# A change to a kernel

A Trainium2 kernel in raw Bass for eight cores. Each change is traced through the code before it is run; then its result is given, and at the end why.

## The kernel

This version passes the check below. Parts that the changes do not touch are left out, as marked.

~~~python
from contextlib import ExitStack
import numpy as np
import concourse.bass as bass
from concourse import mybir
F32 = mybir.dt.float32
F16 = mybir.dt.float16
BF16 = mybir.dt.bfloat16
U32 = mybir.dt.uint32
ALU = mybir.AluOpType
ACT = mybir.ActivationFunctionType
X_AXIS = mybir.AxisListType.X
CORES = 8
P = 128
N, D = 256, 128
T = N // P
# ... lines 16 to 24 left out
W_SCALE = 64.0
# ... lines 26 to 30 left out
RING = 4
class Steps:
    def __init__(self, sem):
        self.sem, self.n = sem, 0
    def inc(self, ins):
        ins.then_inc(self.sem, 1)
        self.n += 1
    def link(self, eng, ins):
        ins.then_inc(self.sem, 1)
        self.n += 1
# ... lines 41 to 47 stand in the diff
        st.inc(ins)
    dve.wait_ge(st.sem, st.n)
    for t in range(T):
# ... lines 51 to 56 stand in the diff
        nc.vector.tensor_scalar(k.xn[:, t, :], k.x[:, t, :], k.mv[:, t, 0:1], k.std[:, t:t + 1],
                                ALU.subtract, ALU.mult).then_inc(k.ln_xn, 1)
    for p in prep:
        p.vector(dve)
def ln_std(nc, k, act, i):
    act.wait_ge(k.ln_var, i + 1)
    nc.scalar.activation(k.std[:, :], k.mv[:, :, 1], ACT.Sqrt, bias=k.ln_eps[:, 0:1]).then_inc(k.ln_std, 1)
def warm_up(nc, k, products, bank=5):
    for _ in range(products):
        nc.tensor.matmul(k.ps[:, bank, :], k.shift_zeros[:, 0:P], k.shift_zeros[:, :], start=True, stop=True)
def ln_tensor(nc, k, pe, i, prep=(), after=None):
# ... lines 68 to 73 left out
    for t in range(T):
        pe.wait_ge(k.ln_xn, T * i + t + 1)
        nc.tensor.transpose(k.ps[:, 7, t * P:(t + 1) * P], k.xn[:, t, :], k.ident).then_inc(k.ln_tp, 1)
    if WARM_TURNED[i]:
        warm_up(nc, k, WARM_TURNED[i])
def ln_scalar(nc, k, act, i, prep=()):
# ... lines 80 to 83 left out
    act.wait_ge(k.ln_tp, T * (i + 1))
    nc.scalar.activation(k.xnT[:, :], k.ps[:, 7, 0:N], ACT.Copy).then_inc(k.ln_T, 1)
# ... lines 86 to 92 stand in the diff
        self.pieces = []
        for tag in ("l0f", "l1f", "l2f", "l3f"):
            cols = k.d[tag + "_up"].shape[1]
            for a in range(0, cols, PIECE):
                self.pieces.append((tag, a, min(PIECE, cols - a), k.up_at[tag] + a))
        self.first = {tag: [p[0] for p in self.pieces].index(tag) for tag in ("l0f", "l1f", "l2f", "l3f")}
    def whole(self, nc, sp, name, dst, src):
        sp.dma_start(dst[:, :], src).then_inc(self.s[name], 16)
    def piece(self, nc, sp, p):
        tag, a, n, _ = self.pieces[p]
# ... lines 103 to 116 stand in the diff
        _, _, n, at = self.pieces[p]
        pool.wait_ge(self.s_hi, p + 1)
        for part in range(parts):
            a, b = n * part // parts, n * (part + 1) // parts
# ... lines 121 to 134 stand in the diff
        for name, dst in (("l0f_aux", k.aux["l0f"]), ("l0f_dn", k.dn["l0f"]), ("l2x", k.w["l2x"])):
            self.whole(nc, sp, name, dst, d[name])
# ... lines 137 to 141 left out
        for name, dst in (("gating", k.gating), ("l2m", k.w["l2m"]), ("l3x", k.w["l3x"]), ("l1f_dn", k.dn["l1f"])):
# ... lines 143 to 151 left out
        sp.wait_ge(attentions[2].done, 1)
        attentions[3].place_keys(nc, sp)
def mlstm(nc, k, prep):
    NH, HD = 4, 32
    W3 = N + P
    SCALE = float(1.0 / np.sqrt(HD))
# ... lines 158 to 163 stand in the diff
    cT = [k.P32[:, i, 512:512 + W3] for i in range(2)]
# ... lines 165 to 178 stand in the diff
    out = k.ps[:, 4, 0:T * NH * (HD + 1)].rearrange("p (t h e) -> p t h e", t=T, h=NH)
    def tensor(pe):
        pe.wait_ge(k.s_fill, 1)
        warm_up(nc, k, WARM_UP)
        pe.wait_ge(L.s["early"], 16)
        pe.wait_ge(L.s["ctx"], 16)
        for t in range(T):
            ins = nc.tensor.transpose(k.ps[:, 5, t * P:(t + 1) * P], k.ctx[:, t, :], k.ident)
        ins.then_inc(s_ctp, 1)
        ln_tensor(nc, k, pe, 0)
        pe.wait_ge(s_wkv, 1)
        pe.wait_ge(s_ctx, 1)
        gates = k.ps[0:36, 6, 0:N]
        nc.tensor.matmul(gates, wg[:, 1, :], k.ctxT[:, :], start=True, stop=False)
        pe.wait_ge(k.ln_T, 1)
        nc.tensor.matmul(gates, wg[:, 0, :], k.xnT[:, :], start=False, stop=True).then_inc(s_g, 1)
        def scores(r):
# ... lines 196 to 198 left out
            nc.tensor.matmul(st[:, N:W3], k.ctxT[hs, P:N], k.xnT[hs, P:N], start=True, stop=True).then_inc(s_st, 1)
        def mask(r):
# ... lines 201 to 209 stand in the diff
            nc.tensor.matmul(out[:, 0, r, :], c[:, 0:P], Vm[:, 0, r, :], start=True, stop=True)
            nc.tensor.matmul(out[:, 1, r, :], c[:, P:N], Vm[:, 0, r, :], start=True, stop=False)
            nc.tensor.matmul(out[:, 1, r, :], c[:, N:W3], Vm[:, 1, r, :], start=False, stop=True).then_inc(s_o, 1)
        def turn(i, src):
# ... lines 214 to 216 left out
            ins.then_inc(s_tp, 1)
# ... lines 218 to 220 left out
        pe.wait_ge(s_mask, 1)
        for r in (0, 1, 3):
            mask(r)
        pe.wait_ge(s_a, 1)
        mask(2)
        turn(0, a_)
        pe.wait_ge(L.s["first_rows"], 16)
        pe.wait_ge(s_ntop, 1)
        log_decay(0)
# ... lines 230 to 244 stand in the diff
        act.wait_ge(s_ctp, 1)
        nc.scalar.activation(k.ctxT[:, :], k.ps[:, 5, 0:N], ACT.Copy).then_inc(s_ctx, 1)
        ln_scalar(nc, k, act, 0)
        nc.scalar.preload_act_table_set("natural_log_exp_and_others")
# ... lines 249 to 256 stand in the diff
        for r in range(NH):
            act.wait_ge(s_lg, r + 1)
            if r >= 2:
                act.wait_ge(s_c, r - 1)
# ... lines 261 to 279 stand in the diff
        ln_vector(nc, k, dve, 0)
        dve.wait_ge(L.s["early"], 16)
        nc.vector.tensor_tensor(wg[:, 1], wg[:, 1], wg[:, 2], ALU.add).then_inc(s_wkv, 1)
        nc.vector.memset(zero, 0.0)
        nc.vector.tensor_copy(k.identb[:, :], k.ident)
        dve.wait_ge(L.s["consts"], 16)
        dve.wait_ge(L.s["first"], 16)
        nc.vector.tensor_copy(k.cmask[:, :], k.mask).then_inc(s_mask, 1)
        nc.vector.tensor_scalar(rms, k.rms_w, 1.0, float(np.sqrt(HD)), ALU.add, ALU.mult)
        dve.wait_ge(s_g, 1)
        st.link(dve, nc.vector.tensor_scalar(f_min, k.ps[f_row, 6, 0:N], k.gate_b[f_row, 1:2], None, ALU.add))
        nc.vector.scalar_tensor_tensor(e1, f_min, -1.0, f_min, ALU.mult, ALU.min).then_inc(s_abs, 1)
        st.link(dve, nc.vector.tensor_scalar(f_min, f_min, 0.0, None, ALU.min))
        dve.wait_ge(s_soft, 1)
        st.link(dve, nc.vector.tensor_tensor(lf, f_min, soft, ALU.subtract))
        st.link(dve, nc.vector.tensor_tensor_scan(cs, lf, zero, 0.0, ALU.add, ALU.add))
        nc.vector.scalar_tensor_tensor(a_, k.ps[i_row, 6, 0:N], k.gate_b[i_row, 0:1], cs, ALU.add, ALU.subtract).then_inc(s_a, 1)
# ... lines 297 to 302 stand in the diff
        nc.vector.tensor_copy(k.small[:, 0:half], cols_psum[:, 0:half]).then_inc(s_cols, 1)
        dve.wait_ge(s_tp, 2)
        nc.vector.tensor_copy(k.small[:, half:2 * half], cols_psum[:, half:2 * half])
        for r in range(NH):
            dve.wait_ge(s_st, r + 1)
            dve.wait_ge(s_d, r + 1)
            if r >= 2:
# ... lines 310 to 326 stand in the diff
        st.link(dve, nc.vector.scalar_tensor_tensor(k.x[:, :, :], k.attn[:, :, :], k.tanh_g[:, 0:1], k.x[:, :, :], ALU.mult, ALU.add))
    return dict(tensor=tensor, scalar=scalar, gpsimd=pool, vector=vector)
class Feed:
    def __init__(self, nc, k, tag, ln, E, K, kind, router, bias=None, guard=None):
        self.nc, self.k, self.tag, self.ln, self.E, self.K, self.kind = nc, k, tag, ln, E, K, kind
        self.router, self.bias, self.guard = router, bias, guard
        self.s_xh, self.s_xl, self.s_logits, self.s_arg, self.s_exp, self.s_G = k.feed_sems
        self.at = ("l0f", "l1f", "l2f", "l3f").index(tag) + 1
        E, K = self.E, self.K
        cut = lambda at, n: k.misc[:, at:at + T * n].rearrange("p (t e) -> p t e", t=T)
        self.pick, self.left = cut(0, E + 8), cut(96, E + 8)
        self.raw, self.ex, self.mask, self.pm = [cut(192 + 64 * i, E) for i in range(4)]
        self.top, self.one = cut(448, 8), k.misc[:, 464:464 + T]
        self.logits = k.ps[:, 7, N:N + T * E].rearrange("p (t e) -> p t e", t=T)
    def inputs_scalar(self, act, prep=()):
        nc, k = self.nc, self.k
# ... lines 343 to 352 stand in the diff
    def logits_tensor(self, pe, ready, count):
        nc, k = self.nc, self.k
        pe.wait_ge(ready, count)
        for t in range(T):
            ins = nc.tensor.matmul(self.logits[:, t, :], k.xnT[:, t * P:(t + 1) * P], self.router, start=True, stop=True)
# ... lines 358 to 364 stand in the diff
    def pads_vector(self, dve):
        self.nc.vector.memset(self.pick[:, :, self.E:], BIG)
    def pick_vector(self, dve):
        nc, st, E, K = self.nc, self.k.dve_steps, self.E, self.K
        logits = self.pick[:, :, 0:E]
        dve.wait_ge(self.s_logits, self.at)
        if self.kind == "sigmoid":
            nc.vector.tensor_copy(self.raw, self.logits).then_inc(self.s_arg, 1)
        if self.bias is None:
            st.link(dve, nc.vector.tensor_copy(logits, self.logits))
        else:
            st.link(dve, nc.vector.tensor_tensor(logits, self.logits, self.bias.unsqueeze(1).to_broadcast([P, T, E]), ALU.add))
# ... lines 377 to 383 stand in the diff
            ins = nc.vector.match_replace(self.left[:, t, 0:E + 8 - K], self.top[:, t, :], self.pick[:, t, 0:E + 8 - K], -BIG)
        st.link(dve, ins)
        st.link(dve, nc.vector.tensor_tensor(self.mask, logits, self.left[:, :, 0:E], ALU.not_equal))
    def weigh_vector(self, dve, midway=None, scale=1.0):
        nc, k, st, E = self.nc, self.k, self.k.dve_steps, self.E
# ... lines 389 to 394 stand in the diff
        if self.kind == "softmax_all":
            nc.vector.tensor_tensor(pm, ex, self.mask, ALU.mult)
# ... lines 397 to 407 left out
        nc.vector.scalar_tensor_tensor(k.G[:, :, 0:E], pm, scale, by_token, ALU.mult, ALU.mult).then_inc(self.s_G, 1)
        dve.wait_ge(self.s_G, self.at)
    def up(self, pe, out, col):
        nc, k = self.nc, self.k
        at = k.up_at[self.tag] + col
# ... lines 413 to 419 stand in the diff
    f = Feed(nc, k, tag, ln, E, 2, "softmax_top", router)
    H = [k.P32[:, i, :].rearrange("p (f n) -> p f n", f=NF) for i in range(R)]
# ... lines 422 to 428 left out
    s_up, s_act, s_xb, s_R, s_var, s_rs, s_gtp, s_gT, s_beta = [k.sem(f"{tag}_{n}") for n in (
        "up", "hidden", "residual", "summed", "var", "rstd", "gates_tp", "gates_T", "beta")]
    s_dn, k.l0f_var = k.l0f_downs, s_var
    bank = lambda e, b: k.ps[:, b, 0:N]
    down = lambda e: k.ps[:, 4 + e % R, 0:N].rearrange("p (t d) -> p t d", t=T)
    def tensor(pe):
# ... lines 435 to 450 left out
        for e in range(E + 1):
# ... lines 452 to 457 left out
            if e == 2:
                pe.wait_ge(f.s_G, f.at)
# ... lines 460 to 462 left out
            if e == 3:
                pe.wait_ge(s_gT, 1)
                for t in range(T):
                    ins = nc.tensor.matmul(k.ps[:, 7, t * P:(t + 1) * P], gT[:, t * P:(t + 1) * P], beta[0:E, :], start=True, stop=True)
                ins.then_inc(s_beta, 1)
# ... lines 468 to 474 stand in the diff
                act.wait_ge(s_dn, e - R + 1)
            for b in range(NF):
                i = e * NF + b
                act.wait_ge(s_up, i + 1)
                nc.scalar.activation(H[e % R][:, b, :], k.ps[:, b, 0:N], ACT.Gelu, bias=b1[:, i:i + 1],
                                     scale=1.0 / W_SCALE).then_inc(s_act, 1)
                if i % 2:
                    L.make_hi(nc, act, 4 + i // 8, i // 2 % 4, 4)
            if e == 2:
                act.wait_ge(s_gtp, 1)
                nc.scalar.activation(gT, k.ps[0:E, 6, 0:N], ACT.Copy).then_inc(s_gT, 1)
        nc.scalar.preload_act_table_set("sqrt_and_others")
    def pool(pool):
        pool.wait_ge(L.s["l0f_aux"], 16)
        pool.wait_ge(k.ln_xn, T * (ln + 1))
        def residual(e):
            if e >= 2:
                pool.wait_ge(s_R, e - 1)
            nc.gpsimd.tensor_tensor(xb[e % 2], k.xn[:, :, :], b2[:, e * D:(e + 1) * D].unsqueeze(1).to_broadcast([P, T, D]),
                                    ALU.add).then_inc(s_xb, 1)
        residual(0)
        residual(1)
        for e in range(E):
            pool.wait_ge(s_var, e + 1)
# ... lines 499 to 513 stand in the diff
            nc.vector.tensor_tensor(Rs[e % 2], down(e), xb[e % 2], ALU.add).then_inc(s_R, 1)
            dve.wait_ge(s_R, e + 1)
# ... lines 516 to 521 left out
            nc.vector.tensor_scalar(frs[e % 2], fmv[e % 2][:, :, 1], 1e-6, None, ALU.add).then_inc(s_var, 1)
# ... lines 523 to 545 left out
    return dict(tensor=tensor, scalar=scalar, gpsimd=pool, vector=vector)
class Gated:
    LAGS = {"swiglu": (5, 4, 4), "gelu": (3, 2, 1), "relu2": (4, 4, 4)}
    def __init__(self, nc, k, tag, kind, gi, units, shared, feed, b1=None, b2=None, make=(), ln=None, src=None, done=None):
        self.done = done
        self.nc, self.k, self.tag, self.kind, self.gi, self.f = nc, k, tag, kind, gi, feed
        self.units, self.shared, self.b1, self.b2, self.make, self.ln, self.src = units, shared, b1, b2, make, ln, src
        self.ring = 2 if kind == "swiglu" else 4
# ... lines 554 to 558 left out
        self.at = ("l1f", "l2f", "l3f").index(tag) + 1
        flat = k.P32[:, :, :].rearrange("p a b -> p (a b)")
# ... lines 561 to 569 left out
        return sum(1 for v in range(u) if v not in self.shared)
# ... lines 571 to 580 left out
    def tensor(self, pe):
        nc, k, f, L, U = self.nc, self.k, self.f, self.k.loads, len(self.units)
# ... lines 583 to 633 left out
        k.loads.need(pe, self.tag, (max(b for _, bs in banks for b in bs) + 1) * P - 1)
# ... lines 635 to 639 left out
        for bank, blocks in banks:
# ... lines 641 to 652 left out
    def scalar(self, act):
# ... lines 654 to 656 left out
        for s in self.steps():
            if s < U:
                bank, n = self.banks(s)[0][0], self.cols(s)
# ... lines 660 to 683 left out
        for _, p in self.make:
# ... lines 685 to 712 left out
    def split_gates(self, dve):
        nc, k, st, E = self.nc, self.k, self.k.dve_steps, self.f.E
        G, hi, lo = k.G[:, :, 0:E], k.G2[:, :, 0:E], k.G2[:, :, 32:32 + E]
        st.link(dve, nc.vector.tensor_copy(hi, G))
        nc.vector.tensor_tensor(lo, G, hi, ALU.subtract).then_inc(self.s_parts, 1)
    def vector(self, dve):
        nc, k, f, st, U = self.nc, self.k, self.f, self.k.dve_steps, len(self.units)
        f.pick_vector(dve)
        early = 0
        if self.kind != "gelu":
# ... lines 723 to 726 left out
            early = 3
# ... lines 728 to 748 left out
def gated_stage(nc, k, ln, g, prep=()):
    def tensor(pe):
        ln_tensor(nc, k, pe, ln, prep)
        g.tensor(pe)
    def scalar(act):
        g.f.inputs_scalar(act, prep)
        g.scalar(act)
    def pool(pool):
        g.pool(pool)
    def vector(dve):
        ln_vector(nc, k, dve, ln, prep)
        g.f.pads_vector(dve)
        g.f.inputs_vector(dve)
        g.vector(dve)
    return dict(tensor=tensor, scalar=scalar, gpsimd=pool, vector=vector)
def values_psum(k, a, bank, t):
    return k.ps[:, bank, t * P:t * P + NHEAD * a.dv].rearrange("p (h e) -> p h e", e=a.dv)
def values_copy(nc, k, a, bank):
    for t in range(T):
# ... lines 768 to 775 stand in the diff
        nc, k, a = self.nc, self.k, self.a
        pe.wait_ge(k.loads.s[a.in_sem], 16)
        if self.groups:
            for g, out in self.groups:
                ins = nc.tensor.matmul(out, a.w["k"][:, g * P:(g + 1) * P], k.ctxT[:, :], start=True, stop=True)
        else:
            for t in range(T):
                out = k.ps[:, self.bank, t * P:(t + 1) * P]
                ins = nc.tensor.matmul(out, k.ctxT[:, t * P:(t + 1) * P], a.w["v"], start=True, stop=a.bias_v is None)
                if a.bias_v is not None:
                    ins = nc.tensor.matmul(out, k.ones[0:1, :], a.bias_v[0:1, :], start=False, stop=True)
# ... lines 787 to 793 stand in the diff
            if self.part:
                act.wait_ge(self.s_packed, 1)
# ... lines 796 to 803 left out
        ins.then_inc(self.s_hi, 1)
    def vector(self, dve):
# ... lines 806 to 812 stand in the diff
            hi = k.hi[:, 4 + g % 2, :]
            if a.bias is None:
                ins = nc.vector.scalar_tensor_tensor(a.K[:, g, :], hi, a.sign_k, kk, ALU.mult, ALU.add)
            else:
                ins = nc.vector.scalar_tensor_tensor(a.K[:, g, :], kk, a.bias[:, 4 + g:5 + g], hi, ALU.add, ALU.add)
        ins.then_inc(self.s_packed, 1)
class ContextChoice:
    def __init__(self, nc, k, a, biased, banks):
        self.nc, self.k, self.a, self.biased, self.banks = nc, k, a, biased, banks
        self.s_p, self.s_hi = k.sem("choice_projected"), k.sem("choice_hi")
        self.kv = k.ps[:, banks[1], 0:T * 16].rearrange("p (t e) -> p t e", t=T)
    def tensor(self, pe):
        nc, k, a = self.nc, self.k, self.a
        pe.wait_ge(k.loads.s[a.in_sem], 16)
        for t in range(T):
            nc.tensor.matmul(self.kv[:, t, :], k.ctxT[:, t * P:(t + 1) * P], a.w["kv"], start=True, stop=True)
        nc.tensor.matmul(k.ps[:, self.banks[0], 0:N], a.w["full"], k.ctxT[:, :], start=True, stop=True).then_inc(self.s_p, 1)
# ... lines 830 to 833 left out
    def scalar(self, act):
        nc, k = self.nc, self.k
        act.wait_ge(k.s_fill, 3)
        act.wait_ge(self.s_p, 1)
        for part in (0, 2):
            nc.scalar.activation(self.spread(part), self.keys(), ACT.Copy)
        nc.scalar.activation(k.Vc[:, :, 0, :], self.kv[:, :, 8:16], ACT.Copy).then_inc(self.s_hi, 1)
        nc.scalar.activation(k.choice[:, :], k.ps[:, self.banks[0], 0:N], ACT.Copy).then_inc(self.s_hi, 1)
    def vector(self, dve):
        nc, k = self.nc, self.k
        dve.wait_ge(self.s_hi, 1)
        nc.vector.tensor_tensor(self.spread(1), self.keys(), self.spread(0), ALU.subtract)
        nc.vector.tensor_tensor(k.Vc[:, :, 1, :], self.kv[:, :, 8:16], k.Vc[:, :, 0, :], ALU.subtract)
        for a in self.biased:
            dve.wait_ge(k.loads.s[a.in_sem], 16)
            nc.vector.tensor_scalar(a.signed[:, 0:4], a.bias[:, 0:4], a.sign_q, None, ALU.mult)
            nc.vector.tensor_scalar(a.signed[:, 4:8], a.bias[:, 4:8], a.sign_k, k.shift_rows, ALU.mult, ALU.add).then_inc(a.s_sb, 1)
class Attention:
# ... lines 852 to 854 left out
    def __init__(self, nc, k, n, tag, ln, kd, dv, scale, w, K, V, in_sem, keys, bias=None, bias_v=None, done=None):
        self.done, self.after = done, None
        self.nc, self.k, self.n, self.tag, self.ln, self.kd, self.dv, self.scale = nc, k, n, tag, ln, kd, dv, scale
# ... lines 858 to 882 left out
        self.attn = k.attn[:, :, 0:NHEAD * dv].rearrange("p t (h e) -> p t h e", h=NHEAD)
# ... lines 884 to 907 left out
        ins = nc.tensor.matmul(self.q_psum(g), self.w["q"][:, g * P:(g + 1) * P], k.xnT[:, :], start=True, stop=True)
# ... lines 909 to 962 left out
        at = 2 * (g % 2)
# ... lines 964 to 1096 left out
        nc, k, st = self.nc, self.k, self.k.dve_steps
# ... lines 1098 to 1113 left out
        nc, k, st, dv = self.nc, self.k, self.k.dve_steps, self.dv
# ... lines 1115 to 1139 left out
        ins = nc.vector.tensor_tensor(self.attn, self.O[:, :, :, 0:dv], self.rs.unsqueeze(3).to_broadcast([P, T, NHEAD, dv]), ALU.mult)
# ... lines 1141 to 1185 left out
    def choice_vector(self, dve):
        nc, k, st = self.nc, self.k, self.k.dve_steps
        top = k.small[:, 64:80].rearrange("p (t j) -> p t j", t=T)
# ... lines 1189 to 1202 left out
def attention_stage(nc, k, a, add, prep=(), pieces=(), after=None):
    def tensor(pe):
        ln_tensor(nc, k, pe, a.ln, prep, after)
        a.tensor(pe)
    def scalar(act):
        ln_scalar(nc, k, act, a.ln, prep)
        a.scalar(act)
# ... lines 1210 to 1214 left out
    def vector(dve):
        ln_vector(nc, k, dve, a.ln, prep)
        a.vector(dve)
        k.dve_steps.link(dve, nc.vector.scalar_tensor_tensor(k.x[:, :, :], k.attn[:, :, :], k.tanh_g[:, add:add + 1], k.x[:, :, :],
                                                             ALU.mult, ALU.add))
    return dict(tensor=tensor, scalar=scalar, gpsimd=pool, vector=vector)
def projected_attention_stage(nc, k, a, add, w_out, later, prep=()):
    s_at = a.done
    s_tp, s_T, s_o = [k.sem(f"{a.tag}_{n}") for n in ("attn_tp", "attn_T", "projected")]
    def tensor(pe):
        ln_tensor(nc, k, pe, a.ln, prep)
        a.tensor(pe)
        warm_up(nc, k, WARM_OUT[0])
        pe.wait_ge(s_at, 1)
        for t in range(T):
            ins = nc.tensor.transpose(k.ps[:, 0, t * P:(t + 1) * P], k.attn[:, t, :], k.ident)
        ins.then_inc(s_tp, 1)
        warm_up(nc, k, WARM_OUT[1])
        pe.wait_ge(s_T, 1)
        for t in range(T):
            ins = nc.tensor.matmul(k.ps[:, 1, t * P:(t + 1) * P], k.attnT[:, t * P:(t + 1) * P], w_out, start=True, stop=True)
        ins.then_inc(s_o, 1)
    def scalar(act):
        ln_scalar(nc, k, act, a.ln, prep)
        a.scalar(act)
        act.wait_ge(s_tp, 1)
        nc.scalar.activation(k.attnT[:, :], k.ps[:, 0, 0:N], ACT.Copy).then_inc(s_T, 1)
# ... lines 1242 to 1244 left out
    def vector(dve):
        ln_vector(nc, k, dve, a.ln, prep)
        a.vector(dve)
        dve.wait_ge(s_o, 1)
        k.dve_steps.link(dve, nc.vector.scalar_tensor_tensor(k.x[:, :, :], k.ps[:, 1, 0:N].rearrange("p (t d) -> p t d", t=T),
                                                             k.tanh_g[:, add:add + 1], k.x[:, :, :], ALU.mult, ALU.add))
    return dict(tensor=tensor, scalar=scalar, gpsimd=pool, vector=vector)
class Latent:
    def __init__(self, nc, k, a, w_out, b_out):
        self.nc, self.k, self.a, self.w_out, self.b_out = nc, k, a, w_out, b_out
        self.s_at = a.done
        self.s_tp, self.s_T, self.s_o, self.s_out = [k.sem(f"{a.tag}_{n}") for n in ("attn_tp", "attn_T", "projected", "tokens_T")]
        self.rows = NHEAD * a.dv
def latent_stage(nc, k, lat, g, prep=()):
    a, rows = lat.a, lat.rows
    def tensor(pe):
        ln_tensor(nc, k, pe, a.ln, prep)
        a.tensor(pe)
        warm_up(nc, k, WARM_OUT[0])
        pe.wait_ge(lat.s_at, 1)
        for t in range(T):
            ins = nc.tensor.transpose(k.ps[0:rows, 0, t * P:(t + 1) * P], k.attn[:, t, 0:rows], k.ident)
        ins.then_inc(lat.s_tp, 1)
        warm_up(nc, k, WARM_OUT[1])
        pe.wait_ge(lat.s_T, 1)
        nc.tensor.matmul(k.ps[:, 1, 0:N], lat.w_out[0:rows, :], k.attnT[0:rows, :], start=True, stop=True).then_inc(lat.s_o, 1)
        g.tensor(pe)
    def scalar(act):
        ln_scalar(nc, k, act, a.ln, prep)
        a.scalar(act)
        act.wait_ge(lat.s_tp, 1)
        nc.scalar.activation(k.attnT[0:rows, :], k.ps[0:rows, 0, 0:N], ACT.Copy).then_inc(lat.s_T, 1)
        act.wait_ge(lat.s_o, 1)
        nc.scalar.activation(k.xh[:, :], k.ps[:, 1, 0:N], ACT.Identity, bias=lat.b_out).then_inc(g.f.s_xh, 1)
        nc.scalar.activation(k.xnT[:, :], k.ps[:, 1, 0:N], ACT.Identity, bias=lat.b_out).then_inc(lat.s_out, 1)
        g.scalar(act)
    def pool(pool):
        g.pool(pool)
    def vector(dve):
        ln_vector(nc, k, dve, a.ln, prep)
        a.vector(dve)
        g.f.pads_vector(dve)
        dve.wait_ge(lat.s_out, 1)
# ... lines 1288 to 1294 stand in the diff
L1X = dict(q=512, k=512, v=D, router=32, router_b=32)
L2X = dict(q=512, kv=16, full=D, out=D)
# ... lines 1297 to 1300 left out
    out, at = {}, 0
# ... lines 1302 to 1305 left out
def program(nc, d, out):
    with ExitStack() as ctx:
        k = Ctx()
        k.d = d
        def sb(name, shape, dt=F32):
            return ctx.enter_context(nc.sbuf_tensor(name, shape, dt))
        k.sem = lambda name: ctx.enter_context(nc.semaphore(name))
        k.x, k.xn, k.ctx, k.attn = [sb(n, [P, T, D]) for n in ("x", "xn", "ctx", "attn")]
# ... lines 1314 to 1316 left out
        k.early = sb("early", [P, sum(EARLY.values())])
# ... lines 1318 to 1327 stand in the diff
        packs = dict(l1x=L1X, l2x=L2X, l2m=L2M, l3x=L3X)
        k.w = {n: sb("w_" + n, [P, sum(spec.values())]) for n, spec in packs.items()}
# ... lines 1330 to 1332 left out
        k.w_hi, k.w_lo = [sb(n, [P, cols["l0f"][0] + cols["l1f"][0]], F16) for n in ("w_hi", "w_lo")]
        downs = sb("w_down", [P, cols["l0f"][1] + cols["l1f"][1]])
        k.up_at, k.dn, at = {}, {}, [0, 0]
# ... lines 1336 to 1338 left out
        at = [0, 0]
# ... lines 1340 to 1342 left out
        k.ring = sb("ring", [P, RING, PIECE])
# ... lines 1344 to 1350 left out
        k.PH_f32, k.PL_f32 = [b[:, :, :].rearrange("p a b -> p (a b)").bitcast(F32) for b in (k.PH, k.PL)]
        V4 = k.PH_f32[:, 4 * N:8 * N].rearrange("p (t h e) -> p t h e", t=T, h=NHEAD)
        k.signed = sb("signed", [P, 16])
        k.G, k.G2 = sb("G", [P, T, 32]), sb("G2", [P, T, 64], F16)
        k.GT2, k.GTf = sb("GT2", [P, N], F16), sb("GTf", [8, N])
# ... lines 1356 to 1362 stand in the diff
        k.l0f_downs, k.s_done, k.s_stored = k.sem("l0f_down"), k.sem("x_done"), k.sem("stored")
        k.dve_steps, k.act_steps = Steps(k.sem("dve_steps")), Steps(k.sem("act_steps"))
        k.feed_sems = [k.sem("feed_" + n) for n in ("x_hi", "x_lo", "logits", "exp_arg", "exp", "gates")]
        k.gated_sems = [k.sem("gated_" + n) for n in ("gate_parts", "gates_tp", "gates_T")]
        k.attention_sems = [k.sem("att_" + n) for n in ("proj", "proj_hi", "packed", "max_scores", "maxima", "shifts", "turned",
# ... lines 1368 to 1371 left out
        att = [Attention(nc, k, 0, "l1x", 2, 8, 8, float(1 / np.sqrt(8.0)), w["l1x"], context_keys, V8, "l1x", "ctx"),
               Attention(nc, k, 1, "l2x", 4, 8, 8, float(1 / np.sqrt(8.0)), w["l2x"], None, V1, "l2x", "chosen", done=k.sem("l2x_attn")),
               Attention(nc, k, 2, "l2m", 5, 4, 4, 0.5, w["l2m"], own_keys, V4, "l2m", "own", bias=w["l2m"]["bias"],
                         bias_v=w["l2m"]["bias_v"], done=k.sem("l2m_attn")),
               Attention(nc, k, 3, "l3x", 6, 8, 8, float(1 / np.sqrt(128.0)), w["l3x"], context_keys, V8, "l3x", "ctx", bias=w["l3x"]["bias"],
                         bias_v=w["l3x"]["bias_v"])]
        att[3].after = att[0]
# ... lines 1379 to 1382 left out
        gated = [Gated(nc, k, "l1f", "swiglu", 3, pairs(0, 36), (0, 1), feed[0], ln=3,
                       make=list(zip((4, 6, 8, 10, 12, 13, 14, 15, 16), range(l1 + 4, len(k.loads.pieces))))),
# ... lines 1385 to 1393 stand in the diff
                  latent_stage(nc, k, latent, gated[1], late[2:3]), attention_stage(nc, k, att[3], 6), gated_stage(nc, k, 7, gated[2])]
        with nc.Block() as block:
            @block.sync
            def _(sp):
                k.loads.sync(nc, sp, att)
                for t in range(T):
                    sp.wait_ge(k.s_done, t + 1)
                    sp.dma_start(out[t * P:(t + 1) * P, :], k.x[:, t, :]).then_inc(k.s_stored, 16)
                sp.wait_ge(k.s_stored, 16 * T)
            @block.tensor
            def _(pe):
# ... lines 1405 to 1407 left out
            def _(act):
# ... lines 1409 to 1411 left out
            def _(dve):
                for stage in stages:
# ... lines 1414 to 1420 stand in the diff
                nc.gpsimd.memset(k.mhalf[:, :], -0.5)
                nc.gpsimd.memset(k.Kc[:, :, :].rearrange("p t n -> p (t n)").bitcast(F32), 0.0)
# ... lines 1423 to 1426 left out
                nc.gpsimd.memset(Vm[:, :, :, 32:33], 1.0).then_inc(k.s_fill, 1)
                pool.wait_ge(k.s_fill, 2)
                nc.gpsimd.memset(k.Kc[:, :, :].rearrange("p t (j r) -> p (t j) r", r=BLK)[:, :, 0:2], SHIFT)
                nc.gpsimd.memset(k.KZ[:, :, :, :].rearrange("p g j n -> p (g j n)").bitcast(F32), 0.0).then_inc(k.s_fill, 1)
                for stage in stages:
                    stage["gpsimd"](pool)
def joined(spec, parts):
    a = np.zeros((P, sum(spec.values())), np.float32)
    at = 0
    for name, width in spec.items():
        part = parts[name]
# ... lines 1438 to 1440 left out
def layouts(i):
# ... lines 1442 to 1453 left out
    gate_w, gate_b = np.zeros((P, 3, 36), np.float32), np.zeros((P, 2), np.float32)
# ... lines 1455 to 1459 left out
    head_row = np.zeros((4, 4, P), np.float32)
    head_row[np.arange(4), np.arange(4)] = 1.0
    row = np.arange(P) % BLK
# ... lines 1463 to 1471 stand in the diff
    o["consts"] = joined(CONSTS, dict(
# ... lines 1473 to 1476 left out
    for part in range(2):
        one_hot[32 * part + np.arange(32), np.arange(32)] = 1.0
    o["gating"] = np.concatenate([one_hot.reshape(P, -1), np.eye(P, dtype=np.float16)], 1)
    first = lambda a: f(a).transpose(1, 0, 2).reshape(D, -1)
# ... lines 1481 to 1522 left out
~~~

## The check

Each version is built for the chip and then run in the instruction-level simulator with its race detector on. The run must end, and the outputs must be finite and agree with the reference within bounds. A version can fail by a data race, a semaphore race, a deadlock, NaN or inf, wrong values, a read of memory that it has not written, or a refusal by the build. The simulator fills memory that was never written with NaN and refuses most reads of bytes that still belong to an earlier tile.

## Change 1, to the kernel above

~~~diff
--- before.py
+++ after.py
@@ -41,7 +41,7 @@
         eng.wait_ge(self.sem, self.n)
 class Ctx:
     pass
-def ln_vector(nc, k, dve, i, prep=()):
+def ln_vector(nc, k, dve, i, prep=(), packs=()):
     st = k.dve_steps
     for t in range(T):
         ins = nc.vector.bn_stats(k.stats[:, t, :], k.x[:, t, :])
@@ -51,6 +51,8 @@
         ins = nc.vector.bn_aggr(k.mv[:, t, :], k.stats[:, t, :])
     ins.then_inc(k.ln_var, 1)
     dve.wait_ge(k.ln_var, i + 1)
+    for p in packs:
+        p.vector(dve)
     dve.wait_ge(k.ln_std, i + 1)
     st.link(dve, nc.vector.reciprocal(k.std[:, :], k.std[:, :]))
     for t in range(T):
@@ -86,7 +88,7 @@
 class Loads:
     def __init__(self, nc, k):
         self.k = k
-        self.s = {n: k.sem("in_" + n) for n in ("x", "early", "ctx", "first", "first_rows", "consts", "l0f_aux", "l0f_dn", "l1x", "l1f_dn", "gating", "l2x",
+        self.s = {n: k.sem("in_" + n) for n in ("tanh_in", "x", "early", "ctx", "first", "first_rows", "consts", "l0f_aux", "l0f_dn", "l1x", "l1f_dn", "gating", "l2x",
                                                 "l2m", "l3x", "l2f_dn", "l3f_dn")}
         self.s_piece = [k.sem(f"in_piece{i}") for i in range(RING)]
         self.s_hi, self.s_lo = k.sem("piece_hi"), k.sem("piece_lo")
@@ -103,14 +105,15 @@
         if p >= RING:
             sp.wait_ge(self.s_lo, p - RING + 1)
         sp.dma_start(self.k.ring[:, p % RING, 0:n], self.k.d[tag + "_up"][:, a:a + n]).then_inc(self.s_piece[p % RING], 16)
-    def make_hi(self, nc, act, p, part=0, parts=1):
+    def make_hi(self, nc, act, p, part=0, parts=1, scale=True):
         _, _, n, at = self.pieces[p]
         if part == 0:
             act.wait_ge(self.s_piece[p % RING], 16 * (p // RING + 1))
         a, b = n * part // parts, n * (part + 1) // parts
         piece = self.k.ring[:, p % RING, a:b]
-        nc.scalar.activation(self.k.w_hi[:, at + a:at + b], piece, ACT.Copy, scale=W_SCALE)
-        ins = nc.scalar.activation(piece, piece, ACT.Copy, scale=W_SCALE)
+        ins = nc.scalar.activation(self.k.w_hi[:, at + a:at + b], piece, ACT.Copy, scale=W_SCALE)
+        if scale:
+            ins = nc.scalar.activation(piece, piece, ACT.Copy, scale=W_SCALE)
         if part == parts - 1:
             ins.then_inc(self.s_hi, 1)
     def make_lo(self, nc, pool, p, parts=1):
@@ -121,14 +124,23 @@
             ins = nc.gpsimd.tensor_tensor(self.k.w_lo[:, at + a:at + b], self.k.ring[:, p % RING, a:b], self.k.w_hi[:, at + a:at + b],
                                           ALU.subtract)
         ins.then_inc(self.s_lo, 1)
+    def scale_lo(self, nc, dve, p):
+        _, _, n, at = self.pieces[p]
+        dve.wait_ge(self.s_hi, p + 1)
+        nc.vector.scalar_tensor_tensor(self.k.w_lo[:, at:at + n], self.k.ring[:, p % RING, 0:n], W_SCALE, self.k.w_hi[:, at:at + n],
+                                       ALU.mult, ALU.subtract).then_inc(self.s_lo, 1)
     def need(self, pe, tag, col):
         pe.wait_ge(self.s_lo, self.first[tag] + col // PIECE + 1)
     def sync(self, nc, sp, attentions):
         k, d = self.k, self.k.d
+        self.whole(nc, sp, "tanh_in", k.tanh_in, d["tanh_in"])
         sp.dma_start(k.x[:, :, :], d["x"].rearrange("(t p) d -> p t d", p=P)).then_inc(self.s["x"], 16)
         self.whole(nc, sp, "early", k.early, d["early"])
         sp.dma_start(k.ctx[:, :, :], d["ctx"].rearrange("(t p) d -> p t d", p=P)).then_inc(self.s["ctx"], 16)
-        for name, dst in (("first", k.first), ("first_rows", k.first_rows), ("consts", k.consts), ("l1x", k.w["l1x"])):
+        self.whole(nc, sp, "first", k.first, d["first"])
+        sp.wait_ge(k.s_eps, 1)
+        sp.dma_start(k.first_rows[0:4, :], d["first_rows"]).then_inc(self.s["first_rows"], 16)
+        for name, dst in (("consts", k.consts), ("l1x", k.w["l1x"])):
             self.whole(nc, sp, name, dst, d[name])
         for p in range(RING):
             self.piece(nc, sp, p)
@@ -158,6 +170,7 @@
     i_row, f_row = slice(0, NH), slice(32, 32 + NH)
     f_min, soft, lf, cs, a_, top, m_, em = [k.PL_f32[0:NH, n * N:(n + 1) * N] for n in range(8)]
     e1, ntop, zero = [k.PH_f32[0:NH, n * N:(n + 1) * N] for n in range(3)]
+    rows = k.PH_f32[:, N:2 * N]
     wg = k.gate_w.rearrange("p (c n) -> p c n", c=3)
     wide = k.P32[:, 0, :]
     dT = [k.P32[:, i, 0:W3] for i in range(2)]
@@ -165,14 +178,15 @@
     Vm = k.P32[:, 2, 0:T * NH * (HD + 1)].rearrange("p (t h e) -> p t h e", t=T, h=NH)
     sq = k.P32[:, 3, 0:N].rearrange("p (t e) -> p t e", t=T)
     rms = k.P32[:, 3, N:N + D]
+    squares = sq.rearrange("p t (h e) -> p t h e", h=NH)
     cols = k.small[:, 0:4 * NH].rearrange("p (i t r) -> p i t r", i=2, t=T)
     aT, emT = cols[:, 0], cols[:, 1]
     n_ = k.small[:, 16:16 + T * NH].rearrange("p (t h) -> p t h", t=T)
     ss = k.small[:, 32:32 + T * NH]
-    s_ctp, s_ctx, s_wkv, s_mask, s_g, s_a, s_abs, s_soft, s_top, s_em, s_ntop, s_tp, s_cols, s_v, s_st, s_lg, s_d, s_c, s_o, s_ss, s_rs = [
+    s_ctp, s_ctx, s_wkv, s_mask, s_g, s_a, s_abs, s_soft, s_top, s_em, s_ntop, s_tp, s_cols, s_v, s_st, s_lg, s_d, s_c, s_o, s_n, s_sq, s_ss, s_rs = [
         k.sem("l0x_" + n) for n in ("ctx_tp", "ctxT", "kv_gates", "mask", "gates", "a", "abs_f", "softplus", "m", "exp_m", "neg_top",
                                     "gate_tp", "gate_cols", "values", "scores", "logdecay", "decay", "weighted", "out",
-                                    "squares", "rstd")]
+                                    "norm", "squares", "square_sums", "rstd")]
     L = k.loads
     lg_bank = lambda r: k.ps[:, 4 + r, :]
     cols_psum = k.ps[:, 0, 400:400 + 4 * NH]
@@ -201,9 +215,9 @@
             nc.tensor.matmul(lg_bank(r)[:, 0:W3], k.identb[:, :], k.cmask[:, :], start=True, stop=False, skip_group_check=True)
         def log_decay(r):
             lg = lg_bank(r)
-            sel = k.head_row[0:NH, r * P:(r + 1) * P]
-            nc.tensor.matmul(lg[:, 0:N], sel, ntop, start=False, stop=False, skip_group_check=True)
-            nc.tensor.matmul(lg[:, N:W3], sel, ntop[:, P:N], start=False, stop=True, skip_group_check=True).then_inc(s_lg, 1)
+            sel = k.head_row[:, r * P:(r + 1) * P]
+            nc.tensor.matmul(lg[:, 0:N], sel, rows, start=False, stop=False, skip_group_check=True)
+            nc.tensor.matmul(lg[:, N:W3], sel, rows[:, P:N], start=False, stop=True, skip_group_check=True).then_inc(s_lg, 1)
         def weigh(r):
             pe.wait_ge(s_c, r + 1)
             c = cT[r % 2]
@@ -230,15 +244,19 @@
         pe.wait_ge(s_em, 1)
         pe.wait_ge(s_cols, 1)
         turn(1, em)
-        log_decay(1)
+        for r in range(1, NH):
+            log_decay(r)
         pe.wait_ge(s_v, 1)
         for r in range(NH):
             weigh(r)
-            if r + 2 < NH:
-                log_decay(r + 2)
-        prep.tensor(pe)
+            if r:
+                warm_up(nc, k, 1, 4 + r)
+        for p in prep:
+            p.tensor(pe)
     def scalar(act):
         st = k.act_steps
+        act.wait_ge(L.s["tanh_in"], 16)
+        nc.scalar.activation(k.tanh_g[:, :], k.tanh_in[:, :], ACT.Tanh).then_inc(k.s_tanh, 1)
         nc.scalar.preload_act_table_set("sqrt_and_others")
         act.wait_ge(k.s_eps, 1)
         ln_std(nc, k, act, 0)
@@ -249,8 +267,8 @@
         act.wait_ge(s_abs, 1)
         st.link(act, nc.scalar.activation(e1, e1, ACT.Exp))
         nc.scalar.activation(soft, e1, ACT.Ln, bias=1.0).then_inc(s_soft, 1)
-        nc.scalar.preload_act_table_set("exp_and_others")
-        nc.scalar.activation(k.tanh_g[:, :], k.g_all, ACT.Tanh).then_inc(k.s_tanh, 1)
+        L.make_hi(nc, act, 0)
+        L.make_hi(nc, act, 1, scale=False)
         act.wait_ge(s_top, 1)
         nc.scalar.activation(em, m_, ACT.Exp, scale=-1.0).then_inc(s_em, 1)
         act.wait_ge(s_cols, 1)
@@ -261,19 +279,22 @@
             lg = lg_bank(r)
             nc.scalar.activation(dT[r % 2][:, 0:N], lg[:, 0:N], ACT.Exp, bias=aT[:, 0, r:r + 1])
             nc.scalar.activation(dT[r % 2][:, N:W3], lg[:, N:W3], ACT.Exp, bias=aT[:, 1, r:r + 1]).then_inc(s_d, 1)
-            if r:
-                L.make_hi(nc, act, r - 1)
-        L.make_hi(nc, act, NH - 1)
         nc.scalar.preload_act_table_set("sqrt_and_others")
+        L.make_hi(nc, act, 2, scale=False)
+        act.wait_ge(s_n, 1)
+        nc.scalar.activation(squares, out[:, :, :, 0:HD], ACT.Square).then_inc(s_sq, 1)
+        L.make_hi(nc, act, 3, 0, 2, scale=False)
+        act.wait_ge(s_ss, 1)
+        nc.scalar.activation(ss, ss, ACT.Sqrt).then_inc(s_rs, 1)
+        L.make_hi(nc, act, 3, 1, 2, scale=False)
         act.wait_ge(L.s["consts"], 16)
-        prep.scalar(act)
+        for p in prep:
+            p.scalar(act)
     def pool(pool):
         pool.wait_ge(L.s["ctx"], 16)
         nc.gpsimd.tensor_copy(Vm[:, :, :, 0:HD], k.ctx[:, :, :].rearrange("p t (h e) -> p t h e", h=NH)).then_inc(s_v, 1)
-        for p in range(2):
-            L.make_lo(nc, pool, p)
-        pool.wait_ge(s_ss, 1)
-        nc.gpsimd.tensor_tensor(ss, ss, k.mhalf[:, 0:T * NH], ALU.pow).then_inc(s_rs, 1)
+        pool.wait_ge(s_lg, 1)
+        L.make_lo(nc, pool, 0)
     def vector(dve):
         st = k.dve_steps
         dve.wait_ge(L.s["x"], 16)
@@ -297,6 +318,7 @@
         dve.wait_ge(s_a, 1)
         st.link(dve, nc.vector.tensor_tensor_scan(top, a_, a_, -3e38, ALU.max, ALU.max))
         nc.vector.tensor_tensor(m_, cs, top, ALU.add).then_inc(s_top, 1)
+        dve.wait_ge(k.s_fill, 1)
         nc.vector.tensor_scalar(ntop, top, -1.0, None, ALU.mult).then_inc(s_ntop, 1)
         half = 2 * NH
         dve.wait_ge(s_tp, 1)
@@ -310,17 +332,19 @@
                 dve.wait_ge(s_o, r - 1)
             nc.vector.scalar_tensor_tensor(cT[r % 2], k.ps[:, r, 0:W3], SCALE, dT[r % 2], ALU.mult, ALU.mult).then_inc(s_c, 1)
         dve.wait_ge(s_o, NH)
-        st.link(dve, nc.vector.tensor_tensor(n_, out[:, :, :, HD], emT, ALU.max))
+        summed = out[:, :, :, 0:HD]
+        at = k.attn[:, :, :].rearrange("p t (h e) -> p t h e", h=NH)
+        flat = n_.rearrange("p t h -> p (t h)")
+        nc.vector.tensor_tensor(n_, out[:, :, :, HD], emT, ALU.max).then_inc(s_n, 1)
+        dve.wait_ge(s_n, 1)
         st.link(dve, nc.vector.tensor_scalar(n_, n_, 1e-6, None, ALU.add))
-        st.link(dve, nc.vector.reciprocal(n_, n_))
-        at = k.attn[:, :, :].rearrange("p t (h e) -> p t h e", h=NH)
-        st.link(dve, nc.vector.tensor_tensor(at, out[:, :, :, 0:HD], n_.unsqueeze(3).to_broadcast([P, T, NH, HD]), ALU.mult))
-        st.link(dve, nc.vector.tensor_tensor(sq, k.attn[:, :, :], k.attn[:, :, :], ALU.mult))
+        nc.vector.scalar_tensor_tensor(flat, flat, HD * 1e-6, flat, ALU.mult, ALU.mult)
+        dve.wait_ge(s_sq, 1)
         st.link(dve, nc.vector.tensor_reduce(ss, sq.rearrange("p t (h e) -> p (t h) e", e=HD), X_AXIS, ALU.add))
-        nc.vector.tensor_scalar(ss, ss, HD * 1e-6, None, ALU.add).then_inc(s_ss, 1)
-        st.link(dve, nc.vector.tensor_tensor(k.attn[:, :, :], k.attn[:, :, :], rms.unsqueeze(1).to_broadcast([P, T, D]), ALU.mult))
-        prep.vector(dve)
+        nc.vector.tensor_tensor(ss, ss, flat, ALU.add).then_inc(s_ss, 1)
+        nc.vector.tensor_tensor(at, summed, rms.rearrange("p (h e) -> p h e", h=NH).unsqueeze(1).to_broadcast([P, T, NH, HD]), ALU.mult)
         dve.wait_ge(s_rs, 1)
+        st.link(dve, nc.vector.reciprocal(ss, ss))
         r4 = ss.rearrange("p (t h) -> p t h", h=NH).unsqueeze(3).to_broadcast([P, T, NH, HD])
         st.link(dve, nc.vector.tensor_tensor(at, at, r4, ALU.mult))
         dve.wait_ge(k.s_tanh, 1)
@@ -343,10 +367,13 @@
         for p in prep:
             p.scalar(act)
         ln_std(nc, k, act, self.ln)
+        self.turned_scalar(act)
+    def turned_scalar(self, act):
+        nc, k = self.nc, self.k
         act.wait_ge(k.ln_tp, T * (self.ln + 1))
         nc.scalar.activation(k.xh[:, :], k.ps[:, 7, 0:N], ACT.Copy).then_inc(self.s_xh, 1)
         nc.scalar.activation(k.xnT[:, :], k.ps[:, 7, 0:N], ACT.Copy).then_inc(k.ln_T, 1)
-        nc.scalar.preload_act_table_set("exp_and_others")
+        nc.scalar.preload_act_table_set("gelu_and_others" if self.kind == "softmax_top" else "exp_and_others")
     def inputs_vector(self, dve):
         dve.wait_ge(self.k.ln_T, self.ln + 1)
         self.nc.vector.tensor_tensor(self.k.xl[:, :], self.k.xnT[:, :], self.k.xh[:, :], ALU.subtract).then_inc(self.s_xl, 1)
@@ -358,7 +385,9 @@
         ins.then_inc(self.s_logits, 1)
     def exp_scalar(self, act):
         act.wait_ge(self.s_arg, self.at)
-        if self.kind == "sigmoid":
+        if self.kind == "softmax_top":
+            self.nc.scalar.activation(self.ex, self.ex, ACT.Tanh).then_inc(self.s_exp, 1)
+        elif self.kind == "sigmoid":
             self.nc.scalar.activation(self.ex, self.raw, ACT.Exp, scale=-1.0).then_inc(self.s_exp, 1)
         else:
             self.nc.scalar.activation(self.ex, self.ex, ACT.Exp).then_inc(self.s_exp, 1)
@@ -377,7 +406,12 @@
         for t in range(T):
             ins = nc.vector.max(self.top[:, t, :], logits[:, t, :])
         st.link(dve, ins)
-        if self.kind != "sigmoid":
+        if self.kind == "softmax_top":
+            nc.vector.tensor_tensor(self.one, self.top[:, :, 0], self.top[:, :, 1], ALU.subtract)
+            st.link(dve, nc.vector.tensor_tensor(self.ex, logits, self.top[:, :, 0:1].to_broadcast([P, T, E]), ALU.subtract))
+            nc.vector.scalar_tensor_tensor(self.ex, self.one.unsqueeze(2).to_broadcast([P, T, E]), 0.5, self.ex,
+                                           ALU.mult, ALU.add).then_inc(self.s_arg, 1)
+        elif self.kind != "sigmoid":
             nc.vector.tensor_tensor(self.ex, logits, self.top[:, :, 0:1].to_broadcast([P, T, E]), ALU.subtract).then_inc(self.s_arg, 1)
         st.link(dve, nc.vector.memset(self.top[:, :, K:8], BIG))
         for t in range(T):
@@ -389,6 +423,11 @@
         one, ex, pm = self.one, self.ex, self.pm
         by_token = one.unsqueeze(2).to_broadcast([P, T, E])
         dve.wait_ge(self.s_exp, self.at)
+        if self.kind == "softmax_top":
+            st.link(dve, nc.vector.scalar_tensor_tensor(pm, ex, 1.0, self.mask, ALU.add, ALU.mult))
+            nc.vector.tensor_scalar(k.G[:, :, 0:E], pm, 0.5 * scale, None, ALU.mult).then_inc(self.s_G, 1)
+            dve.wait_ge(self.s_G, self.at)
+            return
         if self.kind == "sigmoid":
             st.link(dve, nc.vector.tensor_scalar(ex, ex, 1.0, None, ALU.add))
             st.link(dve, nc.vector.reciprocal(ex, ex))
@@ -413,7 +452,7 @@
         for n, (w, x) in enumerate(((k.w_hi, k.xh), (k.w_lo, k.xh), (k.w_hi, k.xl))):
             ins = nc.tensor.matmul(out, w[:, at:at + P], x[:, :], start=(n == 0), stop=(n == 2))
         return ins
-def normed_experts(nc, k, ln, prep=()):
+def normed_experts(nc, k, ln, prep=(), packs=()):
     tag, E, NF, R = "l0f", 8, 4, 2
     a, L = k.aux[tag], k.loads
     router, b1, gamma, b2, beta = a[:, 0:8], a[:, 8:40], a[:, 40:1064], a[:, 1064:2088], a[:, 2088:2216]
@@ -468,7 +507,10 @@
             if e:
                 downs(e - 1)
     def scalar(act):
-        f.inputs_scalar(act, prep)
+        ln_std(nc, k, act, ln)
+        for p in prep:
+            p.scalar(act)
+        f.turned_scalar(act)
         f.exp_scalar(act)
         for e in range(E):
             if e >= R:
@@ -499,15 +541,18 @@
             nc.gpsimd.tensor_tensor(frs[e % 2], frs[e % 2], k.mhalf[:, 0:T], ALU.pow).then_inc(s_rs, 1)
             if e + 2 < E:
                 residual(e + 2)
-            if e in (0, 1, 3, 5):
-                L.make_lo(nc, pool, 2 + (e + 1) // 2)
+            if e in (3, 5):
+                L.make_lo(nc, pool, 4 + (e - 3) // 2)
     def vector(dve):
         st = k.dve_steps
-        ln_vector(nc, k, dve, ln, prep)
+        ln_vector(nc, k, dve, ln, prep, packs)
         f.pads_vector(dve)
         f.inputs_vector(dve)
         f.pick_vector(dve)
         f.weigh_vector(dve)
+        dve.wait_ge(L.s_lo, 1)
+        for p in range(1, RING):
+            L.scale_lo(nc, dve, p)
         def stats(e):
             dve.wait_ge(s_dn, e + 1)
             dve.wait_ge(s_xb, e + 1)
@@ -768,8 +813,9 @@
         ins = nc.scalar.activation(a.V[:, t, :, 0:a.dv], values_psum(k, a, bank, t), ACT.Copy)
     return ins
 class ContextKeys:
-    def __init__(self, nc, k, a, part, bank):
+    def __init__(self, nc, k, a, part, bank, place=None):
         self.nc, self.k, self.a, self.part, self.bank = nc, k, a, part, bank
+        self.place = part if place is None else place
         self.s_p, self.s_hi, self.s_packed = a.key_sems[:3]
         self.groups = [(g, k.ps[:, bank, c:c + N]) for g, c in ((2 * part, 0), (2 * part + 1, N))] if part < 2 else None
     def tensor(self, pe):
@@ -787,7 +833,7 @@
         ins.then_inc(self.s_p, 1)
     def scalar(self, act):
         nc, k, a = self.nc, self.k, self.a
-        act.wait_ge(self.s_p, self.part + 1)
+        act.wait_ge(self.s_p, self.place + 1)
         if self.groups:
             if a.bias is not None:
                 act.wait_ge(a.s_sb, 1)
@@ -806,7 +852,7 @@
         nc, k, a = self.nc, self.k, self.a
         if not self.groups:
             return
-        dve.wait_ge(self.s_hi, self.part + 1)
+        dve.wait_ge(self.s_hi, self.place + 1)
         if a.after is not None:
             dve.wait_ge(a.after.s_place, a.PLACED)
         for g, kk in self.groups:
@@ -1288,7 +1334,7 @@
         nc.vector.tensor_tensor(k.xl[:, :], k.xnT[:, :], k.xh[:, :], ALU.subtract).then_inc(g.f.s_xl, 1)
         g.vector(dve)
     return dict(tensor=tensor, scalar=scalar, gpsimd=pool, vector=vector)
-EARLY = dict(ident=P, gates=8, gate_w=3 * 36, gate_b=2)
+EARLY = dict(ident=P, gate_w=3 * 36, gate_b=2)
 FIRST = dict(rms=D, mask=N + P)
 FIRST_ROWS = dict(head_row=4 * P)
 CONSTS = dict(signs=4, shift=1, iota=N)
@@ -1318,10 +1364,9 @@
         k.consts, k.ones = sb("consts", [P, sum(CONSTS.values())]), sb("ones", [1, P])
         k.Qs, k.hi = sb("Qs", [P, GROUPS, N], F16), sb("hi", [P, GROUPS + 2, N], F16)
         k.first = k.hi[:, :, :].rearrange("p g n -> p (g n)").bitcast(F32)[:, 0:sum(FIRST.values())]
-        k.first_rows = k.Qs[:, :, :].rearrange("p g n -> p (g n)").bitcast(F32)[0:4, 0:sum(FIRST_ROWS.values())]
+        k.first_rows = k.Qs[:, :, :].rearrange("p g n -> p (g n)").bitcast(F32)[:, 0:sum(FIRST_ROWS.values())]
         e = {**views(k.early, EARLY), **views(k.consts, CONSTS), **views(k.first, FIRST), **views(k.first_rows, FIRST_ROWS)}
-        k.ident, k.g_all, k.gate_w, k.gate_b, k.rms_w, k.mask, k.head_row = [e[n] for n in (
-            "ident", "gates", "gate_w", "gate_b", "rms", "mask", "head_row")]
+        k.ident, k.gate_w, k.gate_b, k.rms_w, k.mask, k.head_row = [e[n] for n in ("ident", "gate_w", "gate_b", "rms", "mask", "head_row")]
         k.signs, k.shift_rows, k.iota = e["signs"], e["shift"], e["iota"]
         k.gating = sb("gating", [P, 33 * P], F16)
         k.one_hot, k.identh = k.gating[:, 0:32 * P], k.gating[:, 32 * P:33 * P]
@@ -1356,7 +1401,7 @@
         k.misc, k.small, k.idx_i = sb("misc", [P, 480]), sb("small", [P, 128]), sb("idx_i", [P, T * 8], U32)
         k.cmask = k.Qaug[:, :, :].rearrange("p r n -> p (r n)").bitcast(BF16)[:, 0:N + P]
         k.identb, k.tanh_g, k.mhalf = sb("identb", [P, P], BF16), sb("tanh_g", [P, 8]), sb("minus_half", [P, 8])
-        k.ln_eps = sb("ln_eps", [P, 1])
+        k.ln_eps, k.tanh_in = sb("ln_eps", [P, 1]), sb("tanh_in", [P, 8])
         k.ps = ctx.enter_context(nc.psum_tensor("ps", [P, 8, 512], F32))
         k.ln_var, k.ln_std, k.ln_xn, k.ln_tp, k.ln_T = [k.sem("ln_" + n) for n in ("var", "std", "xn", "tp", "T")]
         k.s_fill, k.s_tanh, k.s_eps = [k.sem(n) for n in ("fill", "tanh", "eps")]
@@ -1385,9 +1430,9 @@
                  Gated(nc, k, "l2f", "gelu", 5, [(e,) for e in range(8)], (), feed[1], b1=w["l2m"]["b1"],
                        b2=w["l2m"]["b2"][0:8, :], src=latent),
                  Gated(nc, k, "l3f", "relu2", 7, [(0,)] + pairs(1, 9), (0,), feed[2], ln=7, done=k.s_done)]
-        early = [ContextKeys(nc, k, att[0], part, (1, 2, 0)[part]) for part in range(3)]
+        early = [ContextKeys(nc, k, att[0], part, (1, 2, 0)[part], place) for place, part in enumerate((2, 0, 1))]
         late = [ContextKeys(nc, k, att[3], part, (1, 1, 0)[part]) for part in range(3)]
-        stages = [mlstm(nc, k, early[0]), normed_experts(nc, k, 1, early[1:]),
+        stages = [mlstm(nc, k, early[0:2]), normed_experts(nc, k, 1, early[2:], early[1:2]),
                   attention_stage(nc, k, att[0], 2, [ContextChoice(nc, k, att[1], att[2:], (0, 1))], (6, 7), k.l0f_var),
                   gated_stage(nc, k, 3, gated[0], late[0:1]),
                   projected_attention_stage(nc, k, att[1], 4, w["l2x"]["out"], att[2], late[1:2]),
@@ -1414,7 +1459,9 @@
                     stage["vector"](dve)
             @block.gpsimd
             def _(pool):
+                nc.gpsimd.memset(k.first_rows, 0.0)
                 nc.gpsimd.memset(k.ln_eps[:, :], LN_EPS).then_inc(k.s_eps, 1)
+                nc.gpsimd.memset(k.PH_f32[:, N:2 * N], 0.0)
                 nc.gpsimd.memset(k.shift_zeros.bitcast(F32), 0.0).then_inc(k.s_fill, 1)
                 nc.gpsimd.memset(k.ones[:, :], 1.0)
                 nc.gpsimd.memset(k.GT2[:, :].bitcast(F32), 0.0)
@@ -1463,9 +1510,9 @@
     signs = np.zeros((P, 4), np.float32)
     for n, (kd, lo) in enumerate(((8, 2), (8, 1), (4, 2), (4, 1))):
         signs[:, n] = np.where((row >= 2 + lo * kd) & (row < 2 + (lo + 1) * kd), -1.0, np.where((row < 2) & (lo == 1), 1.0, 0.0))
+    o["tanh_in"] = np.repeat(np.stack([f(i["g_xattn"]), f(i["g_ffn"])], 1).reshape(1, 8), P, 0)
     o["early"] = joined(EARLY, dict(
-        ident=np.eye(P), gates=np.repeat(np.stack([f(i["g_xattn"]), f(i["g_ffn"])], 1).reshape(1, 8), P, 0),
-        gate_w=gate_w.reshape(P, -1), gate_b=gate_b))
+        ident=np.eye(P), gate_w=gate_w.reshape(P, -1), gate_b=gate_b))
     o["first"] = joined(FIRST, dict(
         rms=np.repeat(np.tile(f(i["L0_xattn_rms_scale"]), 4).reshape(1, D), P, 0),
         mask=np.concatenate([tri, np.zeros((P, P)), tri], 1)))
~~~

### Trace

1. The hunks in order:
   - `ln_vector` gains `packs`, run after the `ln_var` wait.
   - `Loads` gains semaphore `in_tanh_in`.
   - `make_hi` gains `scale`, and `scale_lo` is new on Vector (ring, `w_hi`, `w_lo`, `s_hi`, `s_lo`).
   - `sync` loads `tanh_in` first, and `first_rows` goes to partitions 0 to 3 after `s_eps`.
   - `mlstm`: `rows` is `PH_f32[:, N:2*N]`, with new `squares`, `s_n` and `s_sq`. `log_decay` contracts over 128 rows, all of it before `weigh`. `warm_up` runs in banks 5 to 7, and `prep` is a list.
   - ACT moves tanh, `make_hi`, the squares and the square root. Pool keeps `make_lo(0)`. The norm on Vector is rewritten.
   - `Feed`: tanh form for `softmax_top`.
   - Experts: ACT order, `scale_lo` for pieces 1 to 3, pool `make_lo` 4 and 5.
   - `ContextKeys` gains `place`. `EARLY` loses `gates`, and `tanh_in` is added. Two pool memsets are new.

2. Names. The `mlstm` semaphore list has 23 targets and 23 strings. `tanh_in` is [P, 8] and `o["tanh_in"]` is (128, 8). `k.g_all` goes together with its only printed reader. SBUF is level: 32 bytes are added and 32 removed from `early`. Three semaphores are added; the total cannot be formed from the printed lines.

3. `first_rows`. It is a 128-partition view of `Qs`, 512 fp32 wide. Who writes partitions 4 to 127? Pool's first instruction, `memset(k.first_rows, 0.0)`, does. It carries no increment; the next memset gives `s_eps`. The Trainium skill (GPSIMD Engine Reference) says a Q7 core starts N+1 only once its share of N is finished, and completion needs all eight cores. So `s_eps` at 1 covers both memsets. SP waits for it, then the DMA writes rows 0 to 3, and PE waits `first_rows` 16. All 128 rows are defined and ordered.

4. `rows`. Pool zeroes `PH_f32[:, N:2*N]` before the `shift_zeros` memset that gives `s_fill` 1. Vector has `dve.wait_ge(k.s_fill, 1)` before it writes `ntop` into rows 0 to 3. PE waits `s_ntop`. Rows 4 and up contribute 0 times 0. Vector's `e1` at 0:N and `zero` at 2N:3N do not touch these columns.

5. PSUM in `mlstm`. Can `log_decay(1..3)` before `weigh` harm a bank? The banks are 5, 6 and 7. Bank 6 held the gates, released by `s_a` before `mask(2)`. Each mask product opens its bank and `log_decay` adds to it, with no other opener between. Then `warm_up(nc, k, 1, 4 + r)` overwrites bank 4+r. `weigh(r)` waited `s_c` r+1, Vector gave that after `s_d` r+1, and that increment sits on ACT's last read of bank 4+r. For r = 1, 2, 3 the bank is free. Bank 4 (`out`) is not warmed.

6. Norm. The old result is (s/n)/sqrt(sum(s²/n²) + c). The new one is s/sqrt(sum s² + c·n²), equal for n > 0, and n is at least `em` plus 1e-6. `flat` becomes (n·c)·n after the linked addition. It has no increment, but the later `tensor_reduce` on the in-order Vector queue is linked before `ss + flat`. For bank 4, Vector's maximum ends before `s_n`, ACT squares and gives `s_sq`, and Vector returns with `summed` only after `dve.wait_ge(s_sq, 1)`. No two engines are in the bank together. `at` is written before the linked reciprocal, so the product with `r4` sees it. Each operation has one PSUM input. `rms` lies at N:N+D of `P32[:, 3]`, beyond `squares`.

7. `ContextKeys` order: place 0 is part 2 in bank 0, place 1 is part 0 in bank 1, place 2 is part 1 in bank 2. PE gives `s_p` 1, 2, 3 in that order, and ACT waits place+1. PE enters banks 0 and 1 after `s_c` 4, so scores and `cols_psum` have been read. Part 0's `vector` waits `s_hi` 2, given at the end of ACT's `mlstm`. Part 1's `scalar` waits `s_packed` 1, given by `packs`, which runs before Vector's `ln_std` wait. ACT performs `ln_std` first and needs only `ln_var`, so no circle appears. The skipped `vector` of part 2 returns at once anyway. Where `V8` lies is left out; the values are now written earlier, but after `s_ss`, when the scratch of the first stage is spent.

8. Could an expert product overwrite bank 1 or 2 while Vector packs? Bank 1: the pack precedes `ln_xn` on the Vector queue, and PE transposes after `ln_xn`. Bank 2: its pack comes after `xn`, but `up` has no inner wait and its third product reads `xl`. PE must therefore know `s_xl` before block 0, and `inputs_vector` follows the pack. PE's wait itself is in left-out lines.

9. `s_lo` now has two incrementing engines. Pool gives 1; Vector's `dve.wait_ge(L.s_lo, 1)` then leads to 2, 3, 4. Pool's `make_lo(4)` comes at e = 3 after `s_var` 4, which Vector gives after all `scale_lo`. At e = 5 the index is 4 + 2//2 = 5. The increments form one chain, so no wait can be met by a different one.

10. Contents of the ring. Piece 0 is scaled in place and subtracted by pool. Pieces 1 to 3 stay unscaled, and `scale_lo` takes ring·64 − `w_hi`, the same value. Piece 3 is made in two parts; `s_hi` rises at part 1 of 2. SP refills slot p%4 only after `s_lo`.

11. Deadlock over pieces. `make_hi(4 + i // 8)` starts pieces 4 to 7 as e = 0, 2, 4, 6. Piece 4 needs `s_lo` 1, already given. Piece 5, at e = 2, needs `s_lo` 2 from Vector after `weigh_vector`; that needs logits and ACT's tanh, which ACT issues before its e loop. PE at e = 2 already waits `f.s_G`. The old pool made piece 2 only after `s_var` 1, so PE's weight waits cannot all sit up front. No cycle.

12. Gates. With d = top0 − top1, `ex` is +d/2 for the first and −d/2 for the second. (tanh+1)/2 gives sigmoid(d) and sigmoid(−d), the softmax of two. `one` is covered by the link on the following subtraction, and the mask removes the rest. The form needs K = 2, and the experts pass 2. It also returns without using `midway`; the kinds of the other three feeds are left out. ACT's table preload changes speed in the printed lines, not values.

13. Tanh now reads `tanh_in` after its DMA semaphore and gives `s_tanh` once; Vector's wait for it stands. Removing pool's power leaves no orphan: `s_rs` now comes from ACT's `Sqrt`, followed by Vector's reciprocal.

14. Every traced suspicion closes on a printed wait or on queue order. The riskiest new access is the shared `s_lo` with pieces 1 to 3 on Vector, closed by `dve.wait_ge(L.s_lo, 1)` and pool's wait on `s_var`. What remains is unseen: the other feeds' kinds and the place of `V8`. The forecast is a pass.

Verdict before the run: it passes the check (chance of passing: 83 in 100).

### Result

The version passed the check. It also gave the right result on a Trainium2 chip.

## Why change 1 passed

A near version failed with a data race:

~~~text
PsumBankConflict: PSUM bank conflict (core 0): Activation READ(ps) and the earlier DVE READ(ps) both use PSUM bank 4, partitions 0-31, and nothing orders them: the earlier instruction is DVE instruction #28 and engine Activation is only synchronized with DVE instructions through #27.
Prior Instruction I-2537 : DVE TensorTensor wait:S[l0x_out]>=4 out=[dt.float32@small_set+16:[[128, 128], [1, 8]]] in=[dt.float32@ps_set+2080:[[4096, 128], [33, 8]], dt.float32@small_set+8:[[128, 128], [1, 8]]] op=AluOpType.max  update:S[dve_steps]++1
[cut]
~~~

From that version to this one:

~~~diff
--- before.py
+++ after.py
@@ -184,8 +184,8 @@
     n_ = k.small[:, 16:16 + T * NH].rearrange("p (t h) -> p t h", t=T)
     ss = k.small[:, 32:32 + T * NH]
-    s_ctp, s_ctx, s_wkv, s_mask, s_g, s_a, s_abs, s_soft, s_top, s_em, s_ntop, s_tp, s_cols, s_v, s_st, s_lg, s_d, s_c, s_o, s_sq, s_ss, s_rs = [
+    s_ctp, s_ctx, s_wkv, s_mask, s_g, s_a, s_abs, s_soft, s_top, s_em, s_ntop, s_tp, s_cols, s_v, s_st, s_lg, s_d, s_c, s_o, s_n, s_sq, s_ss, s_rs = [
         k.sem("l0x_" + n) for n in ("ctx_tp", "ctxT", "kv_gates", "mask", "gates", "a", "abs_f", "softplus", "m", "exp_m", "neg_top",
                                     "gate_tp", "gate_cols", "values", "scores", "logdecay", "decay", "weighted", "out",
-                                    "squares", "square_sums", "rstd")]
+                                    "norm", "squares", "square_sums", "rstd")]
     L = k.loads
     lg_bank = lambda r: k.ps[:, 4 + r, :]
@@ -282,5 +282,5 @@
         nc.scalar.preload_act_table_set("sqrt_and_others")
         L.make_hi(nc, act, 2, scale=False)
-        act.wait_ge(s_o, NH)
+        act.wait_ge(s_n, 1)
         nc.scalar.activation(squares, out[:, :, :, 0:HD], ACT.Square).then_inc(s_sq, 1)
         L.make_hi(nc, act, 3, 0, 2, scale=False)
@@ -336,5 +336,6 @@
         at = k.attn[:, :, :].rearrange("p t (h e) -> p t h e", h=NH)
         flat = n_.rearrange("p t h -> p (t h)")
-        st.link(dve, nc.vector.tensor_tensor(n_, out[:, :, :, HD], emT, ALU.max))
+        nc.vector.tensor_tensor(n_, out[:, :, :, HD], emT, ALU.max).then_inc(s_n, 1)
+        dve.wait_ge(s_n, 1)
         st.link(dve, nc.vector.tensor_scalar(n_, n_, 1e-6, None, ALU.add))
         nc.vector.scalar_tensor_tensor(flat, flat, HD * 1e-6, flat, ALU.mult, ALU.mult)
~~~

The easiest place to break was PSUM bank 4 (`out`). After the last `weigh`, Vector reads `out[:, :, :, HD]` for the maximum and ACT reads `out[:, :, :, 0:HD]` for the squares. The columns are disjoint and both accesses are reads, yet the Trainium skill (PSUM page) says two engines on one bank and quadrant collide, reads against reads included, and must be ordered by bank.

The near version let ACT start on `act.wait_ge(s_o, NH)`, the same PE count that releases Vector. Its message names the pair: the ACT read, and DVE instruction #28, the `max` that waits for `S[l0x_out]>=4`. ACT was synchronized with DVE only through #27.

In this version the maximum carries `.then_inc(s_n, 1)` and ACT waits `act.wait_ge(s_n, 1)`. That also implies all four outputs are done, since the maximum itself follows `dve.wait_ge(s_o, NH)`. Vector returns to bank 4 with `summed` only after `dve.wait_ge(s_sq, 1)`, so ACT's read has ended by then. `dve.wait_ge(s_n, 1)` replaces the link that protected Vector's own next read of `n_`.

The simulator and the chip both passed.

The trace in hindsight. The forecast was right. Step 6 decided it: maximum, `s_n`, squares, `s_sq`, then `summed`, which is the ordering the near version lacked. Two sentences elsewhere are too strong. Step 7 calls the scratch of the first stage spent after `s_ss`, but Vector still reads `rms` in `P32[:, 3]`, `ss` and `summed` after it gives that increment. Step 14 says that every suspicion closes on a printed wait or on queue order, though step 8 needs a PE wait that is in left-out lines.

Step 7 left the place of `V8` open, step 8 PE's wait for `s_xl`, and step 12 the kinds of the other feeds; all rest on left-out lines, and the pass shows that none of them breaks this check. Step 11 inferred PE's weight waits from the old pool order and `need` calls that are not printed; the completed run settles that there is no deadlock.

To carry over. When work on one PSUM bank and quadrant is split between Vector and ACT, check that one engine waits for the other's last access, even for two reads of disjoint columns; a shared wait on PE's count does not order them.
